# A change to a kernel

A Trainium2 kernel in raw Bass. Each change is traced through the code before it is run; then its result is given, and at the end why.

## The inputs

The reference program's inputs, by name, type and shape:

~~~text
x: float32 [16, 256, 512]
ctx_1024: float32 [16, 256, 512]
mask_Bx1x1xS2_if1: int32 [16, 1, 1, 256]
mask_BxS2_bk0: bool [16, 256]
L0_xattn_Wv: float32 [512, 512]
L0_xattn_bv: float32 [512]
L0_xattn_Wk: float32 [512, 512]
L0_xattn_bk: float32 [512]
L0_xattn_Wq: float32 [512, 512]
L0_xattn_bq: float32 [512]
L0_xattn_Wo: float32 [512, 512]
L0_xattn_bo: float32 [512]
L0_ffn_w_gate: float32 [2048, 512]
L0_ffn_w_up: float32 [2048, 512]
L0_ffn_w_down: float32 [512, 2048]
L1_xattn_ln_g: float32 [512]
L1_xattn_ln_b: float32 [512]
L1_xattn_Wq: float32 [512, 512]
L1_xattn_Wkv: float32 [512, 1024]
L1_xattn_Wo: float32 [512, 512]
L1_ffn_w_gate: float32 [8, 512]
L1_ffn_w1: float32 [8, 512, 256]
L1_ffn_w2: float32 [8, 256, 512]
L1_ffn_w3: float32 [8, 512, 256]
L1_ffn_sw1: float32 [512, 512]
L1_ffn_sw2: float32 [512, 512]
L1_ffn_sw3: float32 [512, 512]
L1_ffn_expert_bias: float32 [8]
~~~

## The kernel

This version passes the check below. Parts that the changes do not touch are left out, as marked.

~~~python
import concourse.bass as bass
from concourse import mybir
from contextlib import ExitStack
import math
F32 = mybir.dt.float32
F32R = mybir.dt.float32r
BF16 = mybir.dt.bfloat16
U32 = mybir.dt.uint32
ALU = mybir.AluOpType
ACT = mybir.ActivationFunctionType
AX = mybir.AxisListType
P = 128
BATCH, SEQ, DIM = 16, 256, 512
TOK = BATCH * SEQ
KC = DIM // P
QT = SEQ // P
EPS = 1e-5
BIG = 3.0e38
HI, LO = 0, 1
TERMS = ((HI, HI), (LO, HI), (HI, LO))
def wait_for(engine, semaphore, count):
    if not isinstance(count, int) or count > 0:
        engine.wait_ge(semaphore, count)
def wait_apart(engine, semaphore, count):
    if not isinstance(count, int) or count > 0:
        engine.wait_ge(semaphore, count)
        engine.nop(nofuse=True)
class Element:
# ... lines 29 to 33 left out
    def has(self, k):
        return not isinstance(self.n, int) or self.n + k < self.count
    def dma(self):
        return self.index * 16 + 16
def run_elements(engine, count, iteration, ahead=2, group=2, cut=None):
# ... lines 39 to 51 left out
def clear_semaphores(nc, sems):
    nums = sorted(s.num for s in sems)
    at = 0
    while at < len(nums):
        end = at + 1
        while end < len(nums) and nums[end] == nums[end - 1] + 1:
            end += 1
        nc.gpsimd.sem_clear(range(nums[at], nums[end - 1] + 1))
        at = end
def rows_of(t, el, tiles=QT):
    return t[bass.ts(el.n, tiles * P), :].rearrange("(t p) d -> p t d", p=P)
KB = 1024
# ... lines 64 to 68 left out
class UnitOrder:
# ... lines 70 to 79 left out
    def bank(self, u, el):
        if isinstance(el.n, int) and el.n == 0 and u not in self.behind:
            return self.prologue.index(u) % 2
        return self.iteration.index(u) % 2
    def count(self, kinds, u, el):
        def upto(n):
            return sum(v[0] in kinds for v, _ in self.order[:self.place[u, n] + 1])
        if isinstance(el.n, int):
# ... lines 88 to 90 left out
    def before_in_bank(self, u, el):
        n = el.n if isinstance(el.n, int) else self.MIDDLE
# ... lines 93 to 96 left out
def attention_phase(nc, ctx, banks, tag, heads, x_in, ctx_in, mask_in, mask_value, x_out, w_views, q_bias, k_bias,
# ... lines 98 to 102 left out
    QUADS = heads // 4
# ... lines 104 to 107 left out
    def sb(name, at, shape, dt=F32):
        return nc.alloc_sbuf_tensor_at(f"{tag}_{name}", shape, dt, offset=SB_BASE + at)
    smalls = [places["smalls"] * KB]
    def small(name, shape, dt=F32):
        at = smalls[0]
        smalls[0] += (math.prod(shape[1:]) * 4 + 31) // 32 * 32
        return sb(name, at, shape, dt)
# ... lines 115 to 123 left out
    qT = [placed(f"qT{i}", [P, 2, KC, SEQ], F32R) for i in range(2)]
    kT = [placed(f"kT{i}", [P, 2, KC, SEQ], F32R) for i in range(2)]
    xnT = placed("xnT", [P, 2, KC, SEQ], F32R)
    cT = placed("cT", [P, 2, KC, SEQ], F32R)
    cT_odd = [placed(f"cT_odd{part}", [P, KC, SEQ], F32R) for part in (HI, LO)] if prior else None
    xn = placed("xn", [P, QT, DIM])
    probs = placed("probs", [P, 4, 2, QT, SEQ])
    pT = placed("pT", [P, 2, hpg, QT, SEQ])
# ... lines 132 to 134 left out
    oT = [placed(f"oT{i}", [P, 2, KC, SEQ], F32R) for i in range(OT_SETS)]
    oT_last = None if prior else sb("oT_last", 52 * KB, [P, 2, KC, SEQ], F32R)
    mraw = placed("mraw", [P, 2, SEQ], mask_in.dtype)
    mbias = placed("mbias", [P, 2, SEQ])
    bo_row = None if out_bias is None else placed("bo_row", [P, DIM])
    ident = small("ident", [P, P])
    cols = small("cols", [P, 6, KC])
    BQ, BK, BV, GAIN, LBIAS = range(5)
# ... lines 143 to 162 left out
    s_bank, x_bank, pt_bank, o_bank = banks[0:4], banks[4:6], banks[6], banks[7]
    w_loaded = [sem(f"w_loaded{i}") for i in range(4)]
    (cols_loaded, ident_zero, consts_ready, w_gained, w_hi, w_lo, qbias_step, qbias_mm, cols_ready,
# ... lines 166 to 168 left out
     pt_done, even_out, odd_out, pv_done, othi_done, otlo_done, out_done) = [sem(s) for s in (
# ... lines 170 to 173 left out
         "pt_done even_out odd_out pv_done othi_done otlo_done out_done").split()]
# ... lines 175 to 186 left out
    BEHIND = ("o0", "o1")
    POOL_NORMS_EVEN = QUADS == 4
    ROWS_FIRST = "tx0" if QUADS == 2 else None
    def finished(parts):
        return [u.rstrip("b") for u in parts if u[-1] != "a"]
    UNITS = [u for quad in SLOTS for parts in quad for u in finished(parts)]
    ALL, SPLIT = "tvkqo", "tkq"
    PROLOGUE = ["tc0", "tc1", "tx0", "tx1", "k0", "k1", "q0", "v0", "v1", "q1"]
    if prior:
        PROLOGUE = ["tx0", "k0", "tx1", "q0", "v0", "k1", "q1", "v1"]
    units = UnitOrder(PROLOGUE, UNITS, BEHIND, batches)
    NCOLS = sum(b is not None for b in (q_bias, k_bias, v_bias, ln_gain, ln_bias, out_bias))
    def last_batch(el):
        return isinstance(el.n, int) and el.n == batches - 1
    def quads_left(el, q):
        return (el.n - batches) * QUADS + q if isinstance(el.n, int) and el.n >= batches - 2 else None
    def filled(el):
        return QUADS == 4 and last_batch(el)
    def turned_out(el):
        return oT_last if filled(el) else oT[el.par % OT_SETS]
    def bank_of(el, u):
        if u in BEHIND and last_batch(el):
            return {"o0": s_bank[0], "o1": s_bank[1] if QUADS == 4 else pt_bank}[u]
        if u == "o1" and filled(el.plus(1)):
            return x_bank[0]
# ... lines 212 to 218 stand in the diff
    def exists(el, u):
        n = el.n
        return not isinstance(n, int) or 0 <= n + units.offset(u) < batches
    def has_before(el):
        return not isinstance(el.n, int) or el.n > 0
    def rows_first(el):
        return has_before(el) and exists(el, ROWS_FIRST)
    def next_quad(el, q):
        return (el, q + 1) if q + 1 < QUADS else (el.plus(1), 0)
# ... lines 228 to 235 stand in the diff
        bias = {"q": BQ, "k": BK}[u[0]]
        if (q_bias is None and not normed_twice) if u[0] == "q" else k_bias is None:
            bias = None
        return [2 * int(u[1]), 2 * int(u[1]) + 1], bias
    def slot_of(q, h):
        return 2 * (q % 2) + h // 2
    last = Element(0, batches - 1, batches)
    context_from = "v1" if prior else "tc1"
    but_one = Element(0, batches - 2, batches)
    gone = {"x": (xn_ready, batches * QT), "context": (x_done, units.count(ALL, context_from, last)),
            "even context": (x_done, units.count(ALL, context_from, but_one)),
            "xn": (x_done, units.count(ALL, "tx1", last)), "wv": (x_done, units.count(ALL, "v1", last)),
            "wk": (x_done, units.count(ALL, "k1", last)), "wq": (x_done, units.count(ALL, "q1", last)),
            "even q, k": (s_done, (batches - 1) * QUADS * S_SETS), "odd q, k": (s_done, batches * QUADS * S_SETS),
            "scores": (ttr_done, batches * heads * QT), "probs": (pt_done, batches * heads),
            "pT": (pv_done, batches * QUADS), "o_bank": (otlo_done, batches * QUADS),
            "values": (v_done, batches * QT), "work banks": (out_done, (batches - 1) * QT),
            "second work bank": (out_done, (batches - 1) * QT - 1),
            "first scores bank": (out_done, batches * QT - 1), "all": (out_done, batches * QT)}
    made = {"rows": stored, "context": (kept_stored, batches * 32)}
    def turned_context(el, part):
        return cT_odd[part][:] if prior and el.par == 1 else cT[:, part]
    def load_weight(sp, name, half=None):
# ... lines 259 to 263 left out
    def load_columns(sp):
        for n, b in enumerate((q_bias, k_bias, v_bias, ln_gain, ln_bias)):
            if b is not None:
                sp.dma_start(cols[:, n, :], b.rearrange("(k p) -> p k", p=P),
# ... lines 268 to 273 left out
    def load_masks(sp):
        for par in range(2):
            sp.dma_start(mraw[:, par], mask_in[par:par + 1, :].broadcast_to([P, SEQ])).then_inc(m_loaded[par], 16)
    def load_kept(sp, el):
        if not isinstance(el.n, int) or el.n > 1:
# ... lines 279 to 295 left out
    def sync_beside(sp, tile):
        if tile == 29:
            sp.wait_ge(*prior.gone["x"])
            sp.wait_ge(prior.made["rows"][0], 16)
            sp.wait_ge(prior.made["rows"][1], 16)
            load_first(sp, xbuf[0][:], x_in, 0, x_loaded)
    def sync_behind(sp):
        sp.wait_ge(*prior.gone["hidden"])
        sp.wait_ge(prior.made["rows"][0], 32)
        sp.wait_ge(prior.made["rows"][1], 32)
# ... lines 306 to 308 left out
    def sync(sp, beside=None):
# ... lines 310 to 314 left out
        def load(el):
            xs, cs = rows_of(x_in, el), None if prior else rows_of(ctx_in, el)
            ms = mask_in[bass.ds(el.n, 1), :].broadcast_to([P, SEQ])
# ... lines 318 to 345 left out
        else:
            for par in range(2):
                sp.wait_ge(*prior.made["all rows"][par])
            load_kept(sp, Element(0, 1, batches))
        def iteration(el):
            if el.has(2):
                load(el.plus(2))
            if beside and last_batch(el.plus(1)):
                beside.sync_first(sp)
            nxt, prev = el.plus(1), el.plus(-1)
            if has_before(el):
                store(prev)
            if el.has(1):
                rs = rows_of(x_in, nxt)
                if has_before(el):
# ... lines 361 to 366 left out
            if beside and last_batch(el.plus(1)):
# ... lines 368 to 383 left out
    def normalise(pool, el):
# ... lines 385 to 390 left out
        if not isinstance(el.n, int) or el.n > 0:
# ... lines 392 to 407 left out
    def query_bias_rows(pool, step):
# ... lines 409 to 411 left out
        if step < 2:
            for k in (2 * step, 2 * step + 1):
                nc.gpsimd.tensor_scalar(bias_rows[:, k], stage_q[:, k * DIM:(k + 1) * DIM], cols[:, LBIAS, k:k + 1], 0.0,
# ... lines 415 to 417 left out
        to, add = ((0, 1), (2, 3), (0, 2))[step - 2]
# ... lines 419 to 476 left out
    def bias_column(act):
        act.wait_ge(qbias_mm, 1)
        nc.scalar.activation(cols[:, BQ], s_bank[0][:, 0:KC], ACT.Copy, scale=-2.0).then_inc(cols_ready, 1)
    def hi_of_weight(act, name):
# ... lines 481 to 484 left out
        nc.scalar.activation(w[:, HI].rearrange("p k n -> p (k n)"), stage, ACT.Copy).then_inc(w_hi, 1)
# ... lines 486 to 489 left out
    def hi_of(act, el, u):
# ... lines 491 to 495 left out
        if u[0] == "v":
            nc.scalar.activation(vb[:, el.par, t], src[:], ACT.Copy).then_inc(v_done, 1)
        elif u[0] == "t":
# ... lines 499 to 501 left out
            nc.scalar.activation(dst[:, HI, :, t * P:(t + 1) * P],
                                 src[:].rearrange("p (k n) -> p k n", k=KC), ACT.Copy) \
                .then_inc(hi_done, 1)
        else:
            dst = {"q": qT, "k": kT}[u[0]]
            fs, bias = feature_rows(u)
            if bias is None:
                nc.scalar.activation(dst[el.par][:, HI, fs[0]:fs[0] + 2].rearrange("p f n -> p (f n)"),
                                     src[:], ACT.Copy).then_inc(hi_done, 1)
            else:
                for m, f in enumerate(fs):
                    last = nc.scalar.activation(dst[el.par][:, HI, f], src[:, m * SEQ:(m + 1) * SEQ],
                                                ACT.Identity, bias=cols[:, bias, f:f + 1])
                last.then_inc(hi_done, 1)
    def gain_weight(act):
# ... lines 517 to 520 left out
        for k in range(KC):
            rows = stage[:, k * DIM:(k + 1) * DIM]
            nc.scalar.activation(rows, rows, ACT.Identity, scale=cols[:, GAIN, k:k + 1]).then_inc(w_gained, 1)
# ... lines 524 to 527 left out
            if tile == 13:
                bias_column(act)
            hi_of_weight(act, MADE[tile - 10])
    def scalar_units(act, part):
        for u in PROLOGUE[:1] if part == 0 else PROLOGUE[1:3]:
            hi_of(act, Element(0, 0, batches), u)
    def scalar(act, beside=None):
        def hi_of_slot(el, q, j):
            for u in finished(SLOTS[q][j]):
                if exists(el, u) and not (u == ROWS_FIRST and rows_first(el)):
                    hi_of(act, owner(el, u), u)
            if beside and QUADS == 2 and quads_left(el, q):
                beside.scalar_slot(act, quads_left(el, q), j)
        def exps(el, q, h):
            s = slot_of(q, h)
            for t in range(QT):
                act.wait_ge(ttr_done, (el.n * heads + 4 * q + h) * QT + t + 1)
                pr = probs[:, s, h % 2, t]
                nc.scalar.activation(pr, pr, ACT.Exp, bias=negm[:, s, h % 2, t:t + 1], scale=-1.0,
                                     accum_out=ssum[:, s, QT * (h % 2) + t:QT * (h % 2) + t + 1]) \
                    .then_inc(exp_done, 1)
        def probs_out(el, q, j):
            h = 4 * q + j
            act.wait_ge(pt_done, el.n * heads + h + 1)
# ... lines 552 to 566 stand in the diff
            hi_of(act, start, "v0")
            exps(start, 0, 0)
            exps(start, 0, 1)
            hi_of(act, start, "k1")
            exps(start, 0, 2)
            exps(start, 0, 3)
            hi_of(act, start, "q1")
            hi_of(act, start, "v1")
        else:
            hi_of(act, start, "tc0")
            hi_of(act, start, "tc1")
            hi_of_weight(act, "Wk")
            hi_of(act, start, "tx0")
            hi_of(act, start, "tx1")
            hi_of_weight(act, "Wq")
            hi_of(act, start, "k0")
            hi_of_weight(act, "Wv")
            hi_of(act, start, "k1")
            hi_of(act, start, "q0")
            hi_of_weight(act, "Wo")
            hi_of(act, start, "v0")
            exps(start, 0, 0)
            exps(start, 0, 1)
            hi_of(act, start, "v1")
# ... lines 591 to 593 left out
        def quad_of_16(el, q):
# ... lines 595 to 602 left out
            probs_out(el, q, 1)
# ... lines 604 to 611 left out
            probs_out(el, q, 3)
# ... lines 613 to 619 left out
        def quad_of_8(el, q):
# ... lines 621 to 630 left out
            probs_out(el, q, 1)
            if q == 0 and more:
                exps(ne, nq, 1)
            if last_batch(el):
# ... lines 635 to 637 left out
            if not last_batch(el):
# ... lines 639 to 642 left out
            probs_out(el, q, 3)
# ... lines 644 to 650 left out
        attn_hi(Element(0, batches - 1, batches), QUADS - 1)
    def lo_of_weight(dve, name, piece=None):
        n, _, stage, w = WEIGHTS[name]
        hi, lo = (w[:, part].rearrange("p k n -> p (k n)") for part in (HI, LO))
        cut = slice(0, KC * DIM) if piece is None else slice(piece * DIM, (piece + 1) * DIM)
        dve.wait_ge(w_hi, n + 1)
        last = nc.vector.tensor_tensor(lo[:, cut], stage[:, cut], hi[:, cut].bitcast(F32), ALU.subtract)
# ... lines 658 to 685 left out
    def lo_of(dve, el, u):
# ... lines 687 to 694 left out
        if u[0] == "t":
            dst = {"c": cT, "x": xnT}[u[1]]
            cut = slice(t * P, (t + 1) * P)
            nc.vector.tensor_tensor(dst[:, LO, :, cut], src[:].rearrange("p (k n) -> p k n", k=KC),
                                    dst[:, HI, :, cut].bitcast(F32), ALU.subtract).then_inc(lo_done, 1)
            return
        dst = {"q": qT, "k": kT}[u[0]]
        fs, bias = feature_rows(u)
        if bias is None:
            hi, lo = (dst[el.par][:, part, fs[0]:fs[0] + 2].rearrange("p f n -> p (f n)")
                      for part in (HI, LO))
            nc.vector.tensor_tensor(lo, src[:], hi.bitcast(F32), ALU.subtract).then_inc(lo_done, 1)
        else:
            for m, f in enumerate(fs):
                last = nc.vector.scalar_tensor_tensor(
                    dst[el.par][:, LO, f], src[:, m * SEQ:(m + 1) * SEQ], cols[:, bias, f:f + 1],
                    dst[el.par][:, HI, f].bitcast(F32), ALU.add, ALU.subtract)
# ... lines 712 to 722 left out
    def vector(dve, beside=None):
        def scores_out(el, q, h):
            s = slot_of(q, h)
            wait_apart(dve, s_done, (el.n * QUADS + q) * S_SETS + h * S_SETS // 4 + 1)
            for t in range(QT):
                nc.vector.tensor_tensor_reduce(
                    out=probs[:, s, h % 2, t], in0=s_bank[h][:, t * SEQ:(t + 1) * SEQ],
                    in1=mbias[:, el.par], scale=-sm_scale, scalar=BIG, op0=ALU.add, op1=ALU.min,
                    accum_out=negm[:, s, h % 2, t:t + 1]).then_inc(ttr_done, 1)
        def probs_out(el, q, j):
            h = 4 * q + j
            dve.wait_ge(pt_done, el.n * heads + h + 1)
            nc.vector.tensor_copy(pT[:, (h // hpg) % 2, h % hpg].rearrange("p t n -> p (t n)"), pt_bank[:]) \
                .then_inc(even_out, 1)
        def recip(el, q, m):
            s, pair = slot_of(q, 2 * m), el.n * pairs + 2 * q + m
            dve.wait_ge(exp_done, (pair + 1) * 2 * QT)
            nc.vector.reciprocal(rinv[:, s], ssum[:, s]).then_inc(recip_done, 1)
            if POOL_NORMS_EVEN:
                return
            dve.wait_ge(recip_done, pair + 1)
            for t in range(QT):
                pr = probs[:, s, 0, t]
                last = nc.vector.tensor_scalar(pr, pr, rinv[:, s, t:t + 1], None, ALU.mult)
            last.then_inc(even_normed, 1)
        def lo_of_slot(el, q, j):
            for u in finished(SLOTS[q][j]):
                if exists(el, u) and not (u == ROWS_FIRST and rows_first(el)):
                    lo_of(dve, owner(el, u), u)
            if beside and QUADS == 2 and quads_left(el, q):
                beside.vector_slot(dve, quads_left(el, q), j)
        def attn_lo(el, q):
            dve.wait_ge(othi_done, quads_upto(el, q))
# ... lines 756 to 768 stand in the diff
            for h in range(4):
                scores_out(start, 0, h)
            recip(start, 0, 0)
            lo_of(dve, start, "k1")
            row_stats(dve, Element(0, 1, batches))
            recip(start, 0, 1)
            lo_of(dve, start, "q1")
        else:
            row_stats(dve, start)
            lo_of(dve, start, "tc0")
            lo_of(dve, start, "tc1")
            lo_of_weight(dve, "Wk")
            lo_of(dve, start, "tx0")
            lo_of(dve, start, "tx1")
            lo_of_weight(dve, "Wq")
            lo_of(dve, start, "k0")
            lo_of(dve, start, "k1")
            lo_of_weight(dve, "Wv")
            lo_of(dve, start, "q0")
            mask_bias(dve, start)
            lo_of_weight(dve, "Wo")
            dve.wait_ge(mbias_ready, 1)
            for h in range(4):
                scores_out(start, 0, h)
            recip(start, 0, 0)
            row_stats(dve, Element(0, 1, batches))
            lo_of(dve, start, "q1")
        def lows_of_slot_behind(el, q, j):
            pe_el, pq = (el, q - 1) if q > 0 else (el.plus(-1), QUADS - 1)
            if q > 0 or has_before(el):
                for u in finished(SLOTS[pq][j]):
                    if exists(pe_el, u) and not (j == 2 and u[0] == "o") and not (u == "o1" and filled(el)):
                        lo_of(dve, owner(pe_el, u), u)
# ... lines 802 to 808 stand in the diff
            if q == 2 and filled(el):
                rows_out(dve, but_one, 1)
            lows_of_slot_behind(el, q, 2)
            if q == 1:
# ... lines 813 to 818 stand in the diff
                scores_out(ne, nq, 1)
            attn_lo_before(el, q)
            lo_of_slot(el, q, 0)
            if more:
                scores_out(ne, nq, 2)
            probs_out(el, q, 2)
            if more:
                recip(ne, nq, 0)
            lo_of_slot(el, q, 1)
            for u in finished(SLOTS[q][2]):
                if u[0] == "o" and exists(el, u):
                    lo_of(dve, owner(el, u), u)
            if more:
                scores_out(ne, nq, 3)
            if q == 1 and el.has(1):
                mask_bias(dve, el.plus(1))
            if q == 1 and el.has(2):
                row_stats(dve, el.plus(2))
        def quad_of_8(el, q):
            ne, nq = next_quad(el, q)
            more = nq > 0 or el.has(1)
            if q > 0:
                lo_of_slot(el, q - 1, 3)
            elif has_before(el):
# ... lines 843 to 849 left out
            probs_out(el, q, 0)
# ... lines 851 to 859 left out
            if last_batch(el):
# ... lines 861 to 863 left out
            probs_out(el, q, 2)
            if not last_batch(el):
# ... lines 866 to 879 left out
        last = Element(0, batches - 1, batches)
        attn_lo(last, QUADS - 1)
# ... lines 882 to 895 left out
    def bank_free(pe, el, u):
        if u in BEHIND and last_batch(el):
            if QUADS == 4:
                pe.wait_ge(ttr_done, (batches * heads - 3 + int(u[1])) * QT)
            elif u == "o0":
# ... lines 901 to 906 left out
        if u == "o1" and filled(el.plus(1)):
            v, ve = "k1", last
        if v is None:
            if prior:
                pe.wait_ge(*prior.gone["gate bank" if u == "tx0" else "up bank"])
# ... lines 912 to 923 left out
    def use(pe, el, u, ks=None):
# ... lines 925 to 938 left out
        elif u[0] in "vo":
# ... lines 940 to 942 left out
            for k in halves:
                if u[0] == "o" and t == 0:
                    pe.wait_ge(otlo_done, quads_upto(el, k // GPQ))
# ... lines 946 to 950 left out
        else:
# ... lines 952 to 956 left out
            for m, f in enumerate(feature_rows(u)[0]):
                if part == "ab"[1 - m]:
                    continue
                for k in range(KC):
                    for a, b in TERMS:
                        last = nc.tensor.matmul(dst[:, m * SEQ:(m + 1) * SEQ],
# ... lines 963 to 977 left out
    def tensor(pe, beside=None):
# ... lines 979 to 983 left out
        def scores(el, q):
            pe.wait_ge(lo_done, units.count(SPLIT, quad_needs(q), el))
            wait_for(pe, ttr_done, (el.n * QUADS + q) * 4 * QT)
            def products(t, hs):
                for a, b in TERMS:
                    for h in hs:
                        f = (4 * q + h) // hpg
                        r = slice((h % hpg) * hd, (h % hpg + 1) * hd)
                        last = nc.tensor.matmul(
                            s_bank[h][:, t * SEQ:(t + 1) * SEQ],
                            qT[el.par][r, a, f, t * P:(t + 1) * P], kT[el.par][r, b, f],
                            start=((a, b) == TERMS[0]), stop=((a, b) == TERMS[-1]))
                return last
            for n in range(S_SETS):
                for t in range(QT):
                    last = products(t, range(n * hpg, (n + 1) * hpg))
                last.then_inc(s_done, 1)
        def transpose_probs(el, q, j):
            p, m, s = 2 * q + j // 2, j % 2, slot_of(q, j)
            pe.wait_ge(odd_normed if m else even_normed, el.n * pairs + p + 1)
            wait_for(pe, even_out if m else odd_out, el.n * pairs + p + m)
            for kt in range(QT):
                for t in range(QT):
                    last = nc.tensor.transpose(pt_bank[:, kt * SEQ + t * P:kt * SEQ + (t + 1) * P],
                                               probs[:, s, m, t, kt * P:(kt + 1) * P], ident[:])
            last.then_inc(pt_done, 1)
        def probs_v(el, q):
# ... lines 1011 to 1030 stand in the diff
            pe.wait_ge(*prior.gone["all"])
            scores(Element(0, 0, batches), 0)
            for u in PROLOGUE[5:]:
                use(pe, Element(0, 0, batches), u)
        else:
            pe.wait_ge(consts_ready, 2)
            needs = {"k0": "Wk", "q0": "Wq", "v0": "Wv"}
            for u in PROLOGUE[:8]:
                if u in needs:
                    pe.wait_ge(w_lo, WEIGHTS[needs[u]][0] + 1)
                use(pe, Element(0, 0, batches), u)
            scores(Element(0, 0, batches), 0)
            for u in PROLOGUE[8:]:
                use(pe, Element(0, 0, batches), u)
            pe.wait_ge(w_lo, WEIGHTS["Wo"][0] + 1)
        def fill(el, q, j):
            for u, ks in LAST_FILL.get((q, j), ()):
                if u == "gate":
                    beside.first_gate(pe, ks)
                elif u == "up":
                    beside.first_up(pe, ks)
                elif u.startswith("before "):
                    use(pe, el.plus(-1), u[7:], ks)
                else:
                    use(pe, el, u, ks)
        def iteration(el):
            for q in range(QUADS):
                ne, nq = next_quad(el, q)
# ... lines 1059 to 1070 stand in the diff
                        if nq > 0 or el.has(1):
                            scores(ne, nq)
                        if beside and beside.totals_at(el, q):
                            beside.tensor_totals_read(pe)
                        probs_v_before(el, q)
                    if beside and QUADS == 2 and quads_left(el, q):
                        beside.tensor_ahead(pe, quads_left(el, q), j)
                    if filled(el):
                        fill(el, q, j)
                        continue
                    use_slot(el, q, j)
                    if beside and QUADS == 2 and quads_left(el, q):
                        beside.tensor_beside(pe, quads_left(el, q), j)
        run_elements(pe, batches, iteration, ahead=AHEAD, cut=CUT)
        last = Element(0, batches - 1, batches)
        probs_v(last, QUADS - 1)
        if QUADS == 4:
            for u in BEHIND:
                use(pe, last, u, (2,))
            if beside:
                beside.first_gate(pe, 3)
                beside.first_up(pe, 3)
            for u in BEHIND:
                use(pe, last, u, (3,))
# ... lines 1095 to 1108 left out
def ternary_ffn_phase(nc, ctx, banks, tag, x_in, x_out, w_gate, w_up, w_down, prior, tiles=TOK // P):
# ... lines 1110 to 1116 left out
    SCALES_AT = 5
    BLOCKS_AT = 6
    def sb(name, at, shape, dt=F32):
        return nc.alloc_sbuf_tensor_at(f"{tag}_{name}", shape, dt, offset=SB_BASE + at)
# ... lines 1121 to 1125 left out
    def small(name, shape, dt=F32):
        at = smalls[0]
        smalls[0] += (math.prod(shape[1:]) * (4 if dt == F32 else 2) + 31) // 32 * 32
        return sb(name, at, shape, dt)
# ... lines 1130 to 1133 left out
    at = iter((0, 4, 12, 28, 44, 52, 60))
    resb = sb("resb", next(at) * KB, [P, 2, DIM])
    gate = sb("gate", next(at) * KB, [P, 4, DIM])
    hid = sb("hid", next(at) * KB, [P, 2, inner])
    hround = sb("hround", next(at) * KB, [P, 2, inner])
    hq = sb("hq", next(at) * KB, [P, 2, inner], BF16)
    hqT = sb("hqT", next(at) * KB, [P, 2, IK, P], BF16)
    xqT = sb("xqT", next(at) * KB, [P, 2, KC, P], BF16)
# ... lines 1142 to 1167 left out
    gate_turned, up_turned, down_turned = [[sem(f"{w}_turned{half}") for half in range(2)] for w in ("gate", "up", "down")]
# ... lines 1169 to 1172 left out
    sum_bank = banks[7][:, SEQ:]
# ... lines 1174 to 1184 left out
    def rows(t, el):
# ... lines 1186 to 1191 left out
        return (xfirst if el.n in (0, 1) else xbuf)[:, el.par]
    def load_x(sp, el):
        src = rows(x_in, el)
        wait_apart(sp, xn_ready, el.n - 1)
        sp.dma_start(x_rows(el), src).then_inc(x_loaded[el.par], 16)
    def turn_weight(sp, n, i):
        rows_at = slice(i * inner // TURNS, (i + 1) * inner // TURNS)
        sp.dma_start_transpose((wg, wu)[n][:, :, rows_at], tern_rows[n][rows_at]) \
          .then_inc((gate_turned, up_turned)[n][i // (TURNS // 2)], 16)
    def turn_down(sp, i):
        k = IK // TURNS
        sp.dma_start_transpose(wd[:, k * i:k * i + k], tern_down[:, k * i * P:(k * i + k) * P]) \
          .then_inc(down_turned[i // (TURNS // 2)], 16)
    def turn_x(sp, el):
        wait_apart(sp, u_done, (el.n - 1) * NC)
        wait_apart(sp, xq_ready, el.n + 1)
        sp.dma_start_transpose(xqT[:, el.par], xq[:, el.par]).then_inc(tx_out[el.par], 16)
    SUMS = {(0, 1): 0, (0, 2): 1, (0, 3): 2, (5, 0): PIECES - 1}
    def summed_at(el, quad):
        if isinstance(el.n, int) and not 1 <= el.n <= 4:
            return SUMS.get((el.n, quad))
        if el.late or quad == 1:
            return None
        return 3 * el.n + (0, None, 1, 2)[quad]
    def block_at(el, quad):
        if el.late or (isinstance(el.n, int) and BLOCKS_AT <= el.n < BLOCKS_AT + PIECES // 2):
# ... lines 1218 to 1224 stand in the diff
            sp.dma_start(part[:, n], views[n][bass.ts(i, P), :]).then_inc(s_loaded, 16)
    def load_gate(sp, i):
        sp.dma_start(part[:, 0], views[0][bass.ts(i, P), :]).then_inc(gate_loaded, 16)
    def load_others(sp, i):
        for n in (1, 2):
            sp.dma_start(part[:, n], views[n][bass.ts(i, P), :]).then_inc(others_loaded, 16)
    def sync_sums(sp, el):
        for quad in range(4):
            i, b = summed_at(el, quad), block_at(el, quad)
            if i is not None:
                wait_apart(sp, w_abs, i + 1)
                if not isinstance(i, int) or i + 1 < PIECES:
                    load_sums(sp, i + 1)
                else:
                    load_others(sp, 0)
                    load_gate(sp, 0)
            if b is not None and quad % 2 == 0:
                wait_apart(sp, others_integer, b + 1)
                sp.dma_start(tern_rows[1:3, bass.ts(b, P)].rearrange("n p d -> p n d"), tern[:, 1:3]).then_inc(others_free, 16)
                if not isinstance(b, int) or b + 1 < PIECES:
                    load_others(sp, b + 1)
            elif b is not None:
                wait_apart(sp, gate_integer, b + 1)
                sp.dma_start(tern_rows[0, bass.ts(b, P)], tern[:, 0]).then_inc(gate_free, 16)
                if not isinstance(b, int) or b + 1 < PIECES:
                    load_gate(sp, b + 1)
    def sync_first(sp):
        sp.wait_ge(gate_free, (PIECES + 1) * 16)
        sp.wait_ge(others_free, (PIECES + 1) * 16)
        sp.wait_ge(prior.made["rows"][0], 16)
        for el in first[:2]:
# ... lines 1256 to 1258 left out
        for el in first[:2]:
# ... lines 1260 to 1266 left out
    def sync_behind(sp):
        sp.wait_ge(prior.made["rows"][1], 16)
# ... lines 1269 to 1273 left out
    gone = {"x": (xn_ready, tiles), "xn": (xq_ready, tiles), "hidden": (h_round, tiles * HALVES), "even hidden": (h_round, (tiles - 1) * HALVES),
            "gates": (h_done, tiles * NC),
            "gate bank": (silu_done, tiles * NC), "up bank": (h_done, tiles * NC), "all": (out_done, tiles)}
    made = {"rows": stored, "all rows": [(s, tiles // 2 * 16) for s in stored], "context": prior.made["context"]}
# ... lines 1278 to 1280 left out
    def half_of_tile(half):
        return slice(half * HK * P, (half + 1) * HK * P)
    def number(el):
        return el.n if isinstance(el.n, int) else None
    def sync(sp, beside=None):
        def load_res(el):
            src, prev = rows(x_in, el), el.plus(-2)
# ... lines 1288 to 1296 left out
        def iteration(el):
            if beside and number(el):
                beside.sync_beside(sp, el.n)
            if el.n == tiles - 8:
                for stores in prior.made["rows"]:
# ... lines 1302 to 1314 left out
            dst = rows(x_out, el)
# ... lines 1316 to 1363 left out
    def quantise_x(pool, el):
# ... lines 1365 to 1368 left out
        if not isinstance(el.n, int) or el.n > 1:
# ... lines 1370 to 1372 left out
    def gpsimd(pool, beside=None):
        def round_h(el):
            wait_apart(pool, hmax_step, el.n * 2 + 2)
            for half in range(HALVES):
                cut = half_of_tile(half)
                if not isinstance(el.n, int) or el.n > 1:
# ... lines 1379 to 1393 left out
    def scalar_chunk(act, el, quad):
# ... lines 1395 to 1397 left out
        if quad % 2 == 0:
            wait_apart(act, others_rounded, 2 * b + 2)
            wait_apart(act, others_free, 16 * b + 16)
            nc.scalar.activation(tern[:, 1:3].rearrange("p n d -> p (n d)"), part[:, 1:3].rearrange("p n d -> p (n d)"),
                                 ACT.Sign, bias=-MAGIC).then_inc(others_integer, 1)
        else:
            wait_apart(act, gate_rounded, b + 1)
            wait_apart(act, gate_free, 16 * b + 16)
            nc.scalar.activation(tern[:, 0], part[:, 0], ACT.Sign, bias=-MAGIC).then_inc(gate_integer, 1)
# ... lines 1407 to 1411 left out
    def silus(act, el, cs):
        for c in cs:
# ... lines 1414 to 1417 left out
            nc.scalar.activation(gate[:, c % 4], g_bank[c % 2][:], ACT.Silu, scale=xs[:, el.par, 0:1]) \
# ... lines 1419 to 1421 left out
    def scalar(act, beside=None):
        silus(act, first[0], [2, 3])
        silus(act, first[1], [0, 1])
        def integers_h(el, half):
            act.wait_ge(h_round, el.n * HALVES + half + 1)
            if not isinstance(el.n, int) or el.n > 1:
                act.wait_ge(th_out[half][el.par], el.plus(-2).dma())
            cut = half_of_tile(half)
            nc.scalar.activation(hq[:, el.par, cut], hround[:, el.par, cut], ACT.Copy, bias=-MAGIC).then_inc(hq_ready, 1)
# ... lines 1431 to 1450 left out
    def vector_scales(dve, el, quad):
        if isinstance(el.n, int) and (el.n, quad) == (SCALES_AT, 1):
# ... lines 1453 to 1482 left out
        elif quad in (-7, -6):
# ... lines 1484 to 1488 left out
    def hidden(dve, el, cs=range(NC), steady=True):
# ... lines 1490 to 1496 left out
        for c in cs:
            dve.wait_ge(u_done, el.n * NC + c + 1)
            dve.wait_ge(silu_done, el.n * NC + c + 1)
            nc.vector.scalar_tensor_tensor(hid[:, el.par, c * DIM:(c + 1) * DIM], u_bank[c % 2][:],
                                           xs[:, el.par, 1:2], gate[:, c % 4], ALU.mult, ALU.mult) \
# ... lines 1502 to 1605 left out
def routed_ffn_phase(nc, ctx, banks, tag, x_in, out, w_gate, w1, w2, w3, sw1, sw2, sw3, expert_bias, prior, spent, cleared,
                     tiles=TOK // P):
    EXPERTS, HID = w1.shape[0], w1.shape[2]
# ... lines 1609 to 1616 left out
    def sb(name, at, shape, dt=F32):
        return nc.alloc_sbuf_tensor_at(f"{tag}_{name}", shape, dt, offset=SB_BASE + at)
# ... lines 1619 to 1622 left out
    def row_of_smalls(start):
        at = [start]
        def small(name, shape, dt=F32):
            here = at[0]
            at[0] += (math.prod(shape[1:]) * 4 + 31) // 32 * 32
            return sb(name, here, shape, dt)
        return small
    sw = [sb(n, at * KB, [P, 2, KC, DIM], F32R) for n, at in (("s1", 64), ("s3", 132), ("s2", 116))]
    raw = [[sb(f"raw{n}_{half}", at * KB, [P, 2, DIM]) for half, at in enumerate(places)]
           for n, places in enumerate(((12, 188), (16, 195), (0, 60)))]
    raw_gate = sb("raw_gate", 96 * KB, [P, DIM])
    xnT = [sb(f"xnT{i}", at * KB, [P, 2, KC, WIDE], F32R) for i, at in enumerate((80, 44))]
    hidT = [sb(f"hidT{i}", at * KB, [P, 2, KC, WIDE], F32R) for i, at in enumerate((28, 180))]
    EH = EXPERTS // 2
    ew13 = [[sb(f"{n}_{h}", at * KB, [P, EH, KC, HID]) for h, at in enumerate((0, 164))] for n in ("ew1", "ew3")]
    ew2 = [sb(f"ew2_{h}", at * KB, [P, EH, HK, DIM]) for h, at in enumerate((0, 164))]
# ... lines 1639 to 1644 left out
    onehot = [sb(f"onehot{i}", at * KB, [P, 4, P], F32R) for i, at in enumerate((60, 62, 203, 205, 94))]
# ... lines 1646 to 1676 left out
    lower_e, before = [small(n, [P, EXPERTS, EXPERTS]) for n in ("lower_e", "before")]
# ... lines 1678 to 1702 left out
    last = Element(LAST // 2, LAST % 2, groups)
# ... lines 1704 to 1710 left out
    def number(g):
        return g.n if isinstance(g.n, int) else None
    def before_last(g):
        return number(g) == LAST - 1
    def has_before(g):
        return number(g) != 0
# ... lines 1717 to 1720 left out
    def last_order():
        units = [(u, f) for f in range(KC) for u in ("gate", "up", "down before")] + [("down", t) for t in range(TILES)]
# ... lines 1723 to 1747 left out
    def sync_beside(sp):
# ... lines 1749 to 1755 left out
        for par in range(2):
            sp.wait_ge(prior.made["rows"][par], 16)
# ... lines 1758 to 1763 left out
    def sync(sp):
# ... lines 1765 to 1769 left out
        def load_r(g, h):
            src = half_rows(x_in, g, h)
            if has_before(g):
# ... lines 1773 to 1784 left out
        def iteration(g):
            for h in range(2):
                if has_before(g):
# ... lines 1788 to 1840 left out
    def gpsimd(pool):
        def lo_h(g, f):
            wait_apart(pool, h_hi, g.n * KC + f + 1)
            nc.gpsimd.tensor_tensor(hidT[g.par][:, LO, f], hid[:, f % 2], hidT[g.par][:, HI, f].bitcast(F32),
                                    ALU.subtract).then_inc(h_lo, 1)
# ... lines 1846 to 1872 left out
        def iteration(g):
            if number(g) == LAST:
                pool.wait_ge(u_done, LAST * KC)
                nc.gpsimd.memset(hsumT[:], 0.0).then_inc(zeros_again, 1)
                for u, i, half in last_order():
                    if u == "slot" and is_step(i):
                        rows_hi(i)
                    elif u == "up" and half == 1:
# ... lines 1881 to 1889 left out
    def hi_x(act, g, t):
        act.wait_ge(tx_done, g.n * TILES + t + 1)
        nc.scalar.activation(xnT[g.par][:, HI, :, t * P:(t + 1) * P],
                             t_bank[t][:].rearrange("p (k n) -> p k n", k=KC), ACT.Copy).then_inc(tx_hi, 1)
    def scalar_slot(act, quad, j):
        for i in TURNED.get((quad, j), ()):
# ... lines 1896 to 1899 left out
            nc.scalar.activation(sw[n][:, HI, k], turn_bank(i)[:], ACT.Copy).then_inc(w_hi, 1)
# ... lines 1901 to 1904 left out
    def scalar(act):
# ... lines 1906 to 1909 left out
        def hi_h(g, f):
# ... lines 1911 to 1913 left out
            nc.scalar.activation(hidT[g.par][:, HI, f], hid[:, f % 2], ACT.Copy).then_inc(h_hi, 1)
        def logits_out(g):
            act.wait_ge(lT_done, g.n + 1)
            wait_for(act, lg_done, g.n)
            nc.scalar.activation(logitsT[:], l_bank[0:64, :], ACT.Copy).then_inc(lT_out, 1)
# ... lines 1919 to 1921 left out
        def turned_onehot(i):
            wait_for(act, ab_done, 4 * (i - 1))
            act.wait_ge(ohT_done, i + 1)
            nc.scalar.activation(onehotT[:, i % 2], ohT_bank[:], ACT.Copy).then_inc(ohT_out, 1)
# ... lines 1926 to 1932 left out
        def iteration(g):
            if number(g) == LAST:
                for u, i, half in last_order():
# ... lines 1936 to 1940 left out
                    elif u == "gate" and half == 1:
                        silu(g, i)
                    elif u == "up" and half == 1:
                        hi_h(g, i)
                    elif u == "end" and i == 0:
                        act.wait_ge(hsumT_done, 1)
                        act.wait_ge(zeros_again, 1)
                        for half in range(2):
                            nc.scalar.activation(
                                hsumT[:, :, 4 * half:4 * half + 4, 0:EXPERTS],
                                l_bank[:, 0:HK * P].rearrange("p (k c b n) -> p k c b n", k=HK, c=4, b=2)
                                [:, :, :, 0, half * EXPERTS:(half + 1) * EXPERTS], ACT.Copy).then_inc(hsumT_ready, 1)
                    elif u == "end" and i == 1:
                        act.wait_ge(fourths_done, 1)
                        nc.scalar.activation(fourths[:], ab_bank[0][:], ACT.Copy).then_inc(fourths_out, 1)
# ... lines 1956 to 1972 left out
            if number(g) == 0:
                act.wait_ge(table_done, 1)
                nc.scalar.activation(table[:], l_bank[:, 0:HID], ACT.Copy).then_inc(table_hi, 1)
# ... lines 1976 to 1986 left out
    def lo_x(dve, g, t):
        dve.wait_ge(tx_hi, g.n * TILES + t + 1)
        part = xnT[g.par][:, :, :, t * P:(t + 1) * P]
        nc.vector.tensor_tensor(part[:, LO], t_bank[t][:].rearrange("p (k n) -> p k n", k=KC), part[:, HI].bitcast(F32),
                        ALU.subtract).then_inc(tx_lo, 1)
    def vector_slot(dve, quad, j):
        for i in TURNED.get((quad, j), ()):
            n, k = turns[i]
            dve.wait_ge(w_hi, i + 1)
            nc.vector.tensor_tensor(sw[n][:, LO, k], turn_bank(i)[:], sw[n][:, HI, k].bitcast(F32), ALU.subtract) \
                .then_inc(w_lo, 1)
        if (quad, j) == (-1, 1):
# ... lines 1999 to 2003 left out
            nc.vector.tensor_tensor(gateT[:, :, LO, 0:EXPERTS], gate_in, gateT[:, :, HI, 0:EXPERTS].bitcast(F32),
                                    ALU.subtract).then_inc(gate_split, 1)
# ... lines 2006 to 2014 left out
    def vector_behind(dve):
# ... lines 2016 to 2018 left out
        for at in (EXPERTS, 3 * EXPERTS):
            ins = nc.vector.tensor_copy(xT_first[:, :, at:at + EXPERTS],
# ... lines 2021 to 2023 left out
    def vector(dve):
# ... lines 2025 to 2060 left out
        def route_scores(g):
# ... lines 2062 to 2067 left out
            V.tensor_tensor(expo[:], lg[:], over_experts(top[:]), ALU.subtract).then_inc(shifted, 1)
# ... lines 2069 to 2101 left out
        def runs():
# ... lines 2103 to 2106 left out
            step(None, V.tensor_tensor(before[:], l_bank[:, 0:EXPERTS].unsqueeze(1).broadcast_to([P, EXPERTS, EXPERTS]),
                                       lower_e[:], ALU.mult))
            step(None, V.reduce_sum(run_start[:], before[:], AX.X))
# ... lines 2110 to 2120 left out
        def rows_lo(i):
            for j in range(4):
                dve.wait_ge(hrow_hi, 4 * i + j + 1)
                V.scalar_tensor_tensor(hrow[:, i % 2, j, HID:2 * HID], act_a[:, i % 2, j],
                                       weight[:, 2 * i + j // 2, j % 2:j % 2 + 1], hrow[:, i % 2, j, 0:HID].bitcast(F32),
                                       ALU.mult, ALU.subtract).then_inc(hrow_lo, 1)
# ... lines 2127 to 2137 left out
        def iteration(g):
            if number(g) == LAST:
                for u, i, half in last_order():
# ... lines 2141 to 2145 left out
                    elif u == "up" and half == 1:
                        hidden(g, i)
                    elif u == "down before" and half == 1:
# ... lines 2149 to 2160 left out
            for f in range(KC):
# ... lines 2162 to 2174 left out
                if has_before(g):
# ... lines 2176 to 2210 left out
        if (quad, j) in ((-2, 3), (-1, 0)):
# ... lines 2212 to 2238 left out
        if (quad, j) in ROWS_TURNED:
# ... lines 2240 to 2245 left out
    def tensor(pe):
# ... lines 2247 to 2262 left out
        def gate(g, f, ks):
# ... lines 2264 to 2268 left out
        def up(g, f, ks):
# ... lines 2270 to 2293 left out
        def expert_rows(n):
# ... lines 2295 to 2299 left out
            for h in range(2):
                window = slice(EXPERTS - h * EXPERTS, 5 * EXPERTS - h * EXPERTS)
# ... lines 2302 to 2347 left out
        pe.wait_ge(*prior.gone["o_bank"])
        logits_turned(first[0])
        def iteration(g):
            every = range(KC)
            if number(g) == LAST:
                for u, i, half in last_order():
                    ks = every[2 * half:2 * half + 2]
                    if u == "gate":
                        gate(g, i, ks)
                    elif u == "up":
                        up(g, i, ks)
                    elif u == "down before":
# ... lines 2360 to 2372 left out
            for f in range(KC):
                gate(g, f, every)
# ... lines 2375 to 2382 left out
                up(g, f, every)
                if f == 1:
                    logits(g.plus(1))
                if has_before(g):
# ... lines 2387 to 2403 left out
def decoder_kernel(nc, x, ctx_1024, mask_if, mask_bk, a_wv, a_bv, a_wk, a_bk, a_wq, a_bq, a_wo, a_bo, f_gate, f_up, f_down,
                   c_gain, c_bias, c_wq, c_wkv, c_wo, m_gate, m_w1, m_w2, m_w3, m_sw1, m_sw2, m_sw3, m_bias, out):
    def rows(t):
# ... lines 2407 to 2409 left out
    x_rows, ctx_rows, out_rows = rows(x), rows(ctx_1024), rows(out)
    kept = nc.dram_tensor("kept", (2 * BATCH, P, KC, SEQ), F32, kind="Internal").ap()
# ... lines 2412 to 2418 left out
    with ExitStack() as ctx:
        banks = [ctx.enter_context(nc.psum_tensor(f"bank{i}", [P, 512], F32)) for i in range(8)]
# ... lines 2421 to 2466 left out
def kernel(**inputs):
# ... lines 2468 to 2476 left out
    args.append(nc.dram_tensor("out_0_dram", (BATCH, SEQ, DIM), F32, kind="ExternalOutput").ap())
    decoder_kernel(nc, *args)
    return run_bass_kernel_spmd(nc, [arrays], core_ids=[0]).results[0]["out_0_dram"]
~~~

## The check

Each version is built for the chip and then run in the instruction-level simulator with its race detector on. The run must end, and the outputs must be finite and agree with the reference within bounds. A version can fail by a data race, a semaphore race, a deadlock, NaN or inf, wrong values, a read of memory that it has not written, or a refusal by the build. The simulator fills memory that was never written with NaN and refuses most reads of bytes that still belong to an earlier tile.

## Change 1, to the kernel above

~~~diff
--- before.py
+++ after.py
@@ -212,7 +212,7 @@
         return x_bank[units.bank(u, el)]
     LAST_FILL = {(0, 1): [("before o0", (0, 1))], (0, 2): [("before o0", (2, 3))], (0, 3): [("before o1", (0,))],
                  (1, 1): [("before o1", (1,))], (1, 2): [("before o1", (2,))], (1, 3): [("before o1", (3,)), ("gate", 0)],
-                 (2, 1): [("o0", (0,)), ("o1", (0,))], (2, 2): [("up", 0)], (2, 3): [("gate", 1)],
+                 (2, 1): [("up", 0)], (2, 2): [("o0", (0,)), ("o1", (0,))], (2, 3): [("gate", 1)],
                  (3, 0): [("o0", (1,)), ("o1", (1,))], (3, 1): [("up", 1)], (3, 2): [("gate", 2)], (3, 3): [("up", 2)]}
     def owner(el, u):
         return el.plus(units.offset(u))
@@ -228,8 +228,23 @@
     def quad_needs(q):
         return "q" + str(q // 2 if QUADS == 4 else q)
     GPQ = GROUPS // QUADS
+    def scores_lead(q):
+        return QUADS == 2 or q % 2 == 0
     def quad_before(el, q):
         return (el, q - 1) if q > 0 else (el.plus(-1), QUADS - 1)
+    def quads_behind(el, q):
+        if QUADS == 2 or last_batch(el) and q == QUADS - 1:
+            return [quad_before(el, q)] if q > 0 or has_before(el) else []
+        if q % 2 or q == 0 and not has_before(el):
+            return []
+        pe, pq = quad_before(el, q)
+        return [(pe, pq - 1), (pe, pq)]
+    def burst_of(el, q):
+        apart = QUADS == 2 or last_batch(el) and q >= QUADS - 2
+        return (q, q) if apart else (q // 2 * 2, q // 2 * 2 + 1)
+    def attn_columns(q):
+        at = q % 2 * SEQ if QUADS == 4 else 0
+        return slice(at, at + GPQ * SEQ)
     def quads_upto(el, q):
         return el.n * QUADS + q + 1
     def feature_rows(u):
@@ -552,15 +567,15 @@
             nc.scalar.activation(pT[:, (h // hpg) % 2, h % hpg].rearrange("p t n -> p (t n)"),
                                  pt_bank[:], ACT.Copy).then_inc(odd_out, 1)
         def attn_hi(el, q):
-            act.wait_ge(pv_done, quads_upto(el, q))
+            act.wait_ge(pv_done, quads_upto(el, burst_of(el, q)[1]))
             rows = turned_out(el)[:, HI, q * GPQ:(q + 1) * GPQ].rearrange("p g n -> p (g n)")
             if v_bias is None:
-                nc.scalar.activation(rows, o_bank[:, 0:GPQ * SEQ], ACT.Copy).then_inc(othi_done, 1)
+                nc.scalar.activation(rows, o_bank[:, attn_columns(q)], ACT.Copy).then_inc(othi_done, 1)
             else:
-                nc.scalar.activation(rows, o_bank[:, 0:SEQ], ACT.Identity, bias=cols[:, BV, q:q + 1]).then_inc(othi_done, 1)
+                nc.scalar.activation(rows, o_bank[:, attn_columns(q)], ACT.Identity, bias=cols[:, BV, q:q + 1]).then_inc(othi_done, 1)
         def attn_hi_before(el, q):
-            if q > 0 or has_before(el):
-                attn_hi(*quad_before(el, q))
+            for before in quads_behind(el, q):
+                attn_hi(*before)
         start = Element(0, 0, batches)
         if prior:
             hi_of(act, start, "q0")
@@ -756,13 +771,13 @@
             hi, lo = (turned_out(el)[:, part, q * GPQ:(q + 1) * GPQ].rearrange("p g n -> p (g n)")
                       for part in (HI, LO))
             if v_bias is None:
-                nc.vector.tensor_tensor(lo, o_bank[:, 0:GPQ * SEQ], hi.bitcast(F32), ALU.subtract).then_inc(otlo_done, 1)
+                nc.vector.tensor_tensor(lo, o_bank[:, attn_columns(q)], hi.bitcast(F32), ALU.subtract).then_inc(otlo_done, 1)
             else:
-                nc.vector.scalar_tensor_tensor(lo, o_bank[:, 0:SEQ], cols[:, BV, q:q + 1], hi.bitcast(F32),
+                nc.vector.scalar_tensor_tensor(lo, o_bank[:, attn_columns(q)], cols[:, BV, q:q + 1], hi.bitcast(F32),
                                                ALU.add, ALU.subtract).then_inc(otlo_done, 1)
         def attn_lo_before(el, q):
-            if q > 0 or has_before(el):
-                attn_lo(*quad_before(el, q))
+            for before in quads_behind(el, q):
+                attn_lo(*before)
         start = Element(0, 0, batches)
         if prior:
             lo_of(dve, start, "q0")
@@ -802,7 +817,8 @@
         def quad_of_16(el, q):
             ne, nq = next_quad(el, q)
             more = nq > 0 or el.has(1)
-            probs_out(el, q, 0)
+            if not scores_lead(q):
+                probs_out(el, q, 0)
             if beside:
                 beside.vector_scales(dve, el, q)
             recip(el, q, 1)
@@ -813,6 +829,8 @@
                 lows_of_slot_behind(el, q, 3)
             if more:
                 scores_out(ne, nq, 0)
+            if scores_lead(q):
+                probs_out(el, q, 0)
             if q != 1:
                 lows_of_slot_behind(el, q, 3)
             if more:
@@ -1011,20 +1029,21 @@
             pe.wait_ge(even_out, el.n * pairs + 2 * (q + 1))
             pe.wait_ge(odd_out, el.n * pairs + 2 * (q + 1))
             pe.wait_ge(v_done, (el.n + 1) * QT)
-            wait_for(pe, otlo_done, quads_upto(el, q) - 1)
+            if burst_of(el, q)[0] == q:
+                wait_for(pe, otlo_done, quads_upto(el, q) - 1)
             for i in range(GPQ):
                 g = q * GPQ + i
                 for kt in range(QT):
                     for m in range(hpg):
                         c = slice(m * hd, (m + 1) * hd)
-                        last = nc.tensor.matmul(o_bank[c, i * SEQ:(i + 1) * SEQ],
+                        last = nc.tensor.matmul(o_bank[c, attn_columns(q).start + i * SEQ:attn_columns(q).start + (i + 1) * SEQ],
                                                 vb[:, el.par, kt, g * P + m * hd:g * P + (m + 1) * hd],
                                                 pT[:, g % 2, m, kt], start=(kt == 0), stop=(kt == QT - 1),
                                                 skip_group_check=True)
             last.then_inc(pv_done, 1)
         def probs_v_before(el, q):
-            if q > 0 or has_before(el):
-                probs_v(*quad_before(el, q))
+            for before in quads_behind(el, q):
+                probs_v(*before)
         if prior:
             use(pe, Element(0, 0, batches), "q0")
             use(pe, Element(0, 0, batches), "v0")
@@ -1059,12 +1078,12 @@
                 for j in range(4):
                     if j == 0 and q == 0 and QUADS == 2 and rows_first(el):
                         use(pe, owner(el, ROWS_FIRST), ROWS_FIRST)
-                    if j == 0 and QUADS == 2:
+                    if j == 0 and scores_lead(q):
                         if nq > 0 or el.has(1):
                             scores(ne, nq)
                         probs_v_before(el, q)
                     transpose_probs(el, q, j)
-                    if j == 0 and QUADS == 4:
+                    if j == 0 and not scores_lead(q):
                         if beside and beside.totals_at(el, q):
                             wait_for(pe, otlo_done, el.n * QUADS + q - 1)
                             beside.tensor_totals(pe)
@@ -1218,7 +1237,7 @@
             return 2 * el.n - 2 * BLOCKS_AT + quad // 2
         return None
     def totals_at(el, quad):
-        return isinstance(el.n, int) and (el.n, quad) == (SCALES_AT, 2)
+        return isinstance(el.n, int) and (el.n, quad) == (SCALES_AT, 3)
     views = (w_gate, w_up, w_down.rearrange("r (h c) -> (r h) c", c=DIM))
     def load_sums(sp, i):
         for n in range(3):
~~~

### Trace

1. Hunks in order.
- H1: in `LAST_FILL`, (2,1) becomes `up 0` and (2,2) becomes `o0`/`o1` with k=0; uses `otlo_done`, `s_bank[0]`, `s_bank[1]`.
- H2: new `scores_lead`, `quads_behind`, `burst_of`, `attn_columns`.
- H3: ScalarE `attn_hi` waits on `pv_done` for the end of the burst and reads `o_bank[:, attn_columns(q)]`.
- H4: VectorE `attn_lo` reads the same columns; its `othi_done` wait is unchanged.
- H5, H6: VectorE `probs_out(el, q, 0)` moves behind `scores_out(ne, nq, 0)` for even q.
- H7: `probs_v` waits on `otlo_done` only for the first quad of a burst and writes `attn_columns(q)`.
- H8: on PE, even q issues `scores` and `probs_v_before` ahead of transpose 0.
- H9: `totals_at` moves to quad 3; uses `sum_bank = banks[7][:, SEQ:]`.

2. Numbers. For QUADS=2, `quads_behind` is the old rule, `burst_of` is (q,q), columns start at 0 and `scores_lead` is true, so that phase is unchanged. For QUADS=4: heads=16, pairs=8; the definitions of hd and GROUPS are left out. DIM/16 gives hd=32, hpg=4, and the old read `o_bank[:, 0:SEQ]` with bias column q fits GPQ=1. Columns are 0:256 for even q and 256:512 for odd q, inside the 512-column bank. In a middle batch n, q=0 handles [(n-1,2),(n-1,3)], q=2 handles [(n,0),(n,1)], odd q nothing. In the last batch q=3 handles (15,2) alone and the tail (15,3). Each quad is handled once and in order, so `pv_done`, `othi_done` and `otlo_done` keep their totals.

3. Do two quads in one bank spoil the sums? Each quad's group opens with `start=(kt == 0)` and closes at kt=1 before the next quad's matmuls are issued. The Trainium skill, "PSUM — Partial Sum Buffer", states that such a start clears written-bits and not data, so quad 0's finished columns survive quad 1's start.

4. Can PE, ScalarE and VectorE meet in `o_bank`? The same page states that two engines in one bank and quadrant collide even on different columns, and even as two readers. The three pairings for the burst (n,0),(n,1):
- PE against ScalarE: `attn_hi(n,0)` waits `pv_done >= 4n+2`, the increment on the last matmul of quad 1. Closed.
- Next burst against readers: `probs_v(n,2)` waits `otlo_done >= 4n+2`, both lows; each low followed its high through `othi_done`. `probs_v(n,3)` is issued behind that wait. Closed.
- ScalarE against VectorE: ScalarE issues `attn_hi(n,0)` and `attn_hi(n,1)` back to back, both on `pv_done >= 4n+2`. `attn_lo(n,0)` waits `dve.wait_ge(othi_done, quads_upto(el, q))`, which is 4n+1, met by the first high. VectorE may then read `o_bank[:, 0:256]` while ScalarE reads `o_bank[:, 256:512]`, all 128 partitions of bank 7. No printed wait asks for 4n+2 there. The call site of `attn_hi_before` in ScalarE's `quad_of_16` is left out.

Does a wait ahead of `attn_lo_before` on VectorE close it indirectly? At even q VectorE passes `recip(el, q, 1)`, `scores_out(ne, nq, 0)`, `probs_out(el, q, 0)`, the lows and `scores_out(ne, nq, 1)`. These wait on `exp_done`, `s_done`, `pt_done` and presumably `hi_done` for an earlier slot. None is shown to follow the second high. In the passing version one quad sat in the bank, so `othi_done` separated the two readers; that separation is lost. The first such burst is (0,0),(0,1) at batch 0, q=2. This is an unordered pair of accesses to one bank, possible on the schedule rather than certain to overlap.

5. Is `pT` overwritten before the delayed product reads it? `pT[:, (h // hpg) % 2]` has two halves. Quad q (even) reuses the half of quad q-2. PE at j=0 of q issues `probs_v(q-2)`, `probs_v(q-1)` and then `transpose_probs(el, q, 0)`; the copy into `pT` waits `pt_done >= 16n+4q+1`. The Trainium skill, "TensorE: Matmul & The Clock Gate", states that matmuls end in program order, so the reads are complete. Quad q+1 reuses the half of q-1, read earlier still. In the last batch q=3 writes half 1, read by `probs_v(15,1)` at q=2. Safe.

6. `vb[:, el.par]`: `probs_v(n-1,2)` now runs at (n,0), where `probs_v(n-1,3)` already read the same parity. It moves slightly earlier than before relative to transpose 0, so no later overwrite is reached.

7. Deadlock at even q? PE `scores(ne, nq)` waits `ttr_done >= (4n+q+1)*8`, all scores of quad q, issued by VectorE in the previous quad, and `lo_done` for `quad_needs(nq)`. For nq=1 that is "q0" and for nq=3 "q1", the same unit that nq-1 needed, except the prologue: at (0,0) nq=1 needs q0, done. At (0,2) nq=3 needs q1, already needed by nq=2. `probs_v(q-1)` waits `even_out` and `odd_out` of quad q-1, produced in that quad. `probs_v(q-2)` waits lows issued at q-2. VectorE `scores_out(ne, nq, 0)` waits `s_done`, which PE now gives before transpose 0, and `probs_out(el, q, 0)` follows. These chains point backwards. Output units wait `otlo_done >= quads_upto(el, k)`; for batch n-1, k=2 is now produced at (n,0) together with k=3, after `scores_out(ne, nq, 1)`. `SLOTS` is left out.

8. H1. `o0` k=0 of batch 15 waits `otlo_done >= 61`, issued by VectorE at q=2 before `probs_out(el, 2, 2)`, depending on PE work at j=0. `bank_free` waits `ttr_done >= (256-3+1)*2 = 508` for `o1`, the scores of head 1 in quad 3, issued at q=2 ahead of `attn_lo_before`. k=1 at (3,0) needs 62, also from q=2. k=2 and k=3 in the tail need 63 and 64. No cycle shows.

9. H9. At (5,3), PE waits `otlo_done >= 5*4+3-1 = 22`: lows of (5,0) and (5,1), so columns 256:512 are drained before the totals are written. `tensor_totals_read` follows before the burst at (6,0); q=3 has no product. The reader side, `vector_scales` at VectorE q=3, and its conditions are left out; line `(el.n, quad) == (SCALES_AT, 1)` is unchanged and its relation to the totals cannot be followed.

10. Weighing. The sums, `pT`, `vb`, the last-batch fill and the counts close on printed lines. The open place is step 4: `attn_lo` of the first quad in a burst is released by the first high while the second high reads the same PSUM bank, from batch 0 onward. The totals at batch 5 come later and rest on unprinted lines. The forecast is a PSUM bank conflict reported as a data race, with a pass possible if ScalarE's unprinted order puts both highs ahead of something VectorE waits for.

Verdict before the run: it fails with a data race (chance of passing: 42 in 100).

### Result

The version failed with a data race.

~~~text
PsumBankConflict: PSUM bank conflict (core 0): DVE READ(bank7) and the earlier Activation READ(bank7) both use PSUM bank 7, partitions 0-31, and nothing orders them: the earlier instruction is Activation instruction #57 and engine DVE is only synchronized with Activation instructions through #56.
Prior Instruction I-5086 : ACT Activation wait:S[a_pv_done]>=2 out=[dt.float32r@a_oT0_68_set+256:[[2048, 128], [1, 256]]] in=[dt.float32@bank7_set+256:[[512, 128], [1, 256]], dt.float32@a_cols_74_set+9:[[24, 128], [1, 1]], 1, 0] func=ActivationFunctionType.Identity  update:S[a_othi_done]++1
Current Instruction I-8647 : DVE TensorScalarPtr wait:S[a_othi_done]>=1 out=[dt.float32r@a_oT0_68_set+1024:[[2048, 128], [1, 256]]] in=[dt.float32@bank7_set:[[512, 128], [1, 256]], dt.float32@a_cols_74_set+8:[[24, 128], [1, 1]], dt.float32@a_oT0_68_set:[[2048, 128], [1, 256]]] op0=AluOpType.add reverse0=False op1=AluOpType.subtract reverse1=False apply_transpose=False is_tensor_scalar_addr=False is_scalar_tensor_tensor=True is_tensor_tensor_scan=False negate_second_output=False  update:S[a_otlo_done]++1
~~~

## Trying a fix

Step 4 found this: Activation's second high, on columns 256:512 of bank7, against DVE's first low, on 0:256, released by a_othi_done>=1. The low has to wait for the count of its burst's last high, here 2, as `attn_hi` already does on `pv_done`.

~~~diff
--- before.py
+++ after.py
@@ -768,5 +768,5 @@
                 beside.vector_slot(dve, quads_left(el, q), j)
         def attn_lo(el, q):
-            dve.wait_ge(othi_done, quads_upto(el, q))
+            dve.wait_ge(othi_done, quads_upto(el, burst_of(el, q)[1]))
             hi, lo = (turned_out(el)[:, part, q * GPQ:(q + 1) * GPQ].rearrange("p g n -> p (g n)")
                       for part in (HI, LO))
~~~

Both highs of a burst now precede its first low, so the two readers are apart in every batch. Both highs wait only on `pv_done`, already complete for the burst, so no cycle appears; in the last batch, quads 2 and 3 keep their own counts. What remains open is the totals moved to quad 3 of batch 5, whose VectorE side is left out. A pass is likely. Chance of passing: 82 in 100.

The patched version passed the check.

The pass confirms that waiting for the burst's last high orders the two readers of bank 7, without a deadlock; the patched version was not run on a chip. The patch cures the fault and keeps every hunk. It gives up the overlap of the first low with the second high, which the bank forbids. The totals at quad 3 raised no fault, though no run tested that hunk alone.

## Why change 1 failed

The deciding rule is the one that step 4 takes from the Trainium skill, "PSUM — Partial Sum Buffer": readers of one bank and quadrant collide too, on disjoint columns as well. Before the change the next high waited on a `pv_done` that PE gave only after `otlo_done` of the quad before. That page reports a collision error and wrong read data on trn2, so a chip can raise that error or read wrong values when the reads overlap.

The trace in hindsight. The forecast was right, and step 4 decided it. The result settles the doubt of steps 4 and 10: neither ScalarE's unprinted order nor an earlier VectorE wait covers the second high. Step 2 inferred hd=32 and GPQ=1; the 256-column operands in the message fit. Steps 4, 7 and 9 rested partly on left-out lines. In step 6 only the product of (n-1,3) moves earlier; that of (n-1,2) moves later, from quad 3 of batch n-1 to quad 0 of batch n, and its order against later writes of `vb` is that of the product of (n-1,3), as the step also says. The patched version passed with one changed wait, so the totals at (5,3), the `LAST_FILL` swap and the reordering raised no fault in the simulator.

To carry over. When a change packs two results into one PSUM bank that two engines access, check that every access by one engine is ordered against every access by the other in the same bank and quadrant, reads against reads included, and not only where both use the same columns.
